# A change to a kernel

A Trainium2 kernel in raw Bass for eight cores. Each change is traced through the code before it is run; then its result is given, and at the end why.

## The inputs

From the reference program:

~~~python
kernel_name = 'mk_macaron_d1_jaxref_4096_d1529a'
def setup_inputs(seed: int = 0):
    np.random.seed(seed)
    _w = jnp.asarray
    def _L0_attn_setup():
        import jax, jax.numpy as jnp
        import numpy as np
        BH = 32
        BW = 32
        key = jax.random.key(seed)
        k1, k2, k3, k4 = jax.random.split(key, 4)
        B, S, K, N = (2, 2048, 4096, 4096)
        data = jax.random.normal(k1, (B, S, K), dtype=jnp.float32)
        weight = jax.random.normal(k2, (N, K), dtype=jnp.float32) * 0.02
        bias = jax.random.normal(k3, (N,), dtype=jnp.float32) * 0.02
        Nb, Kb = (N // BH, K // BW)
        block_on = jax.random.uniform(k4, (Nb, Kb)) < 0.3
        mask = jnp.repeat(jnp.repeat(block_on, BH, axis=0), BW, axis=1).astype(jnp.int32)
        return {'data': data, 'mask': mask, 'weight': weight, 'bias': bias}
    _L0_attn_in = _L0_attn_setup()
    def _L0_ffn_setup():
        import jax, jax.numpy as jnp
        import numpy as np
        O, G, GS = (4096, 32, 128)
        I = G * GS
        B, S = (2, 2048)
        key = jax.random.key(seed)
        k1, k2, k3, k4, k5 = jax.random.split(key, 5)
        x = jax.random.normal(k1, (B, S, I), dtype=jnp.float32)
        qweight = jax.random.randint(k2, (O, G, GS), 0, 16, dtype=jnp.int32)
        scales = jax.random.uniform(k3, (O, G, 1), dtype=jnp.float32) * 0.05 + 0.001
        scaled_zeros = jax.random.normal(k4, (O, G, 1), dtype=jnp.float32) * 0.05
        bias = jax.random.normal(k5, (O,), dtype=jnp.float32) * 0.02
        return {'x': x, 'qweight': qweight, 'scales': scales, 'scaled_zeros': scaled_zeros, 'bias': bias}
    _L0_ffn_in = _L0_ffn_setup()
    _d = {
        "L0_attn_data": _L0_attn_in["data"],
        "L0_attn_mask": _L0_attn_in["mask"],
        "L0_attn_weight": _L0_attn_in["weight"],
        "L0_attn_bias": _L0_attn_in["bias"],
        "L0_ffn_qweight": _L0_ffn_in["qweight"],
        "L0_ffn_scales": _L0_ffn_in["scales"],
        "L0_ffn_scaled_zeros": _L0_ffn_in["scaled_zeros"],
        "L0_ffn_bias": _L0_ffn_in["bias"],
    }
    _x0 = _d["L0_attn_data"]
    _d["L0_attn_data"] = jax.random.normal(jax.random.fold_in(jax.random.key(seed), 1), (4, 2048, 4096), dtype=_x0.dtype)
    del _x0
    return _d
~~~

## The kernel

This version passes the check below. Lines that stand in the diff are not repeated here, as marked.

~~~python
import ml_dtypes
import numpy as np
from contextlib import ExitStack
import concourse.bass as bass
import concourse.mybir as mybir
from concourse.bass_utils import run_bass_kernel_spmd
F32 = mybir.dt.float32
# ... lines 8 to 14 stand in the diff
D = 4096
TOK = 1024
EPS = 1e-5
NB = 8
NS = 8
NG = 4
# ... lines 21 to 42 stand in the diff
    return before[-1] if before else None
# ... lines 44 to 49 stand in the diff
    qd = nc.dram_tensor("qd", [NS * NG * 4, 128, 1024], I16, kind="ExternalInput").ap()
    wd = nc.dram_tensor("wd", [WTILES, 128, 512], F32, kind="ExternalInput").ap()
    md = nc.dram_tensor("md", [128, 128 * 256], I32, kind="ExternalInput").ap()
    sd = nc.dram_tensor("sd", [32, D], F32, kind="ExternalInput")
    zd = nc.dram_tensor("zd", [32, D], F32, kind="ExternalInput")
    fb = nc.dram_tensor("fb", [1, D], F32, kind="ExternalInput")
    ab = nc.dram_tensor("ab", [1, D], F32, kind="ExternalInput")
    idn = nc.dram_tensor("idn", [128, 128], BF16, kind="ExternalInput").ap()
    y = nc.dram_tensor("y", [TOK, D], F32, kind="ExternalOutput").ap()
    st = ExitStack()
    E = st.enter_context
# ... lines 61 to 67 stand in the diff
    mv = E(nc.sbuf_tensor("mv", [128, 2 * NB], F32))
    istd = E(nc.sbuf_tensor("istd", [128, NB], F32))
# ... lines 70 to 98 stand in the diff
    p_tr = sem("pe_piece_transposed")
    v_prod = sem("v_q_times_scale")
    v_w = sem("v_chunk_dequantized")
    v_wm = sem("v_tile_masked")
    v_ev = sem("v_accumulated")
    v_te = sem("v_piece_copied")
    v_bn = sem("v_bnstats")
    v_agg = sem("v_aggregated")
    v_eps = sem("v_eps")
    v_rcp = sem("v_reciprocal")
    v_neg = sem("v_negmean")
    v_mr = sem("v_mask_summed")
    v_bm = sem("v_blockmask")
    a_istd = sem("a_istd")
# ... lines 113 to 130 stand in the diff
        else:
            eng.wait_ge(p_acc, 7 * (8 * l + s) + t + 1)
    def copied(eng, l, t, k):
# ... lines 134 to 209 stand in the diff
            sc.wait_ge(v_rcp, n)
            sc.activation(istd[:, t:t + 1], mv[:, 2 * t + 1:2 * t + 2], AF.Sqrt).then_inc(a_istd, 1)
            sc.wait_ge(a_istd, n)
            sc.wait_ge(v_neg, n)
# ... lines 214 to 256 stand in the diff
                    copy_transposed(l, t)
                elif t:
# ... lines 259 to 340 stand in the diff
            else:
                v.scalar_tensor_tensor(r, ps[t][:], 0.5, r, ALU.mult, ALU.add).then_inc(v_ev, 1)
        def slab_stats(l, s, t):
            if l:
                v.wait_ge(v_ev, 8 * (8 * (l - 1) + s) + t + 1)
                if s == 0:
                    v.wait_ge(v_agg, 8 * (l - 1) + t + 1)
# ... lines 348 to 437 stand in the diff
                copied(te, l, *tr_before(l, t, k))
            elif l:
# ... lines 440 to 453 stand in the diff
                    copied(te, l, *tr_last(l, t))
            for kk in range(8):
                if t == 0 and kk % 2 == 0:
# ... lines 457 to 464 stand in the diff
                    ins.then_inc(p_acc, 1)
                if tr is not None and kk % 2 == 1:
                    transpose_piece(tr[0], tr[1], kk // 2)
        te.wait_ge(s_id, 16)
        for k in range(4):
# ... lines 470 to 479 stand in the diff
                for t in range(4):
                    block(G, t, (l, t + 2))
                block(G + 1, 0, (l, 6))
                block(G + 1, 1, (l, 7))
                for gg, t0 in ((1, 2), (0, 4), (1, 4)):
                    for t in range(t0, t0 + 2 if t0 == 2 else NB):
# ... lines 486 to 492 stand in the diff
        blk.gpsimd(gpsimd_program)
        blk.vector(vector_program)
        blk.tensor(tensor_program)
    st.close()
    return nc
_CACHE = {}
def _get_nc():
    if "nc" not in _CACHE:
        _CACHE["nc"] = build_nc()
    return _CACHE["nc"]
def kernel(L0_attn_data, L0_attn_mask, L0_attn_weight, L0_attn_bias,
           L0_ffn_qweight, L0_ffn_scales, L0_ffn_scaled_zeros, L0_ffn_bias):
    def by_position(a):
        n = a.shape[0]
        return np.ascontiguousarray(a.reshape(n, 128, 32).transpose(0, 2, 1).reshape(n, D))
    def tiles(w):
        return w.reshape(128, 8, 4, 128, 32).transpose(1, 4, 3, 2, 0).reshape(8, 32, 128, 512)
    x = by_position(np.asarray(L0_attn_data, dtype=np.float32).reshape(8192, D))
    q = tiles(np.asarray(L0_ffn_qweight).reshape(D, D).astype(np.int16))
    qd = np.ascontiguousarray(q.reshape(8, 16, 2, 128, 512).transpose(0, 1, 3, 2, 4).reshape(128, 128, 1024))
    wd = np.ascontiguousarray(tiles(np.asarray(L0_attn_weight, dtype=np.float32)).reshape(256, 128, 512))
    mask = np.asarray(L0_attn_mask).astype(np.int8).reshape(128, 32, 128, 32)
    md = np.ascontiguousarray(mask.transpose(2, 0, 1, 3)).reshape(128, 128 * 1024).view(np.int32)
    sd = by_position(np.asarray(L0_ffn_scales, dtype=np.float32).reshape(D, 32).T)
    zd = by_position(np.asarray(L0_ffn_scaled_zeros, dtype=np.float32).reshape(D, 32).T)
    fb = by_position(np.asarray(L0_ffn_bias, dtype=np.float32).reshape(1, D))
    ab = by_position(np.asarray(L0_attn_bias, dtype=np.float32).reshape(1, D))
    idn = np.eye(128).astype(ml_dtypes.bfloat16)
    common = {"idn": idn, "qd": qd, "wd": wd, "md": md, "sd": sd, "zd": zd, "fb": fb, "ab": ab}
    in_maps = [dict(common, x_in=np.ascontiguousarray(x[TOK * c:TOK * (c + 1)]))
               for c in range(8)]
    nc = _get_nc()
    res = run_bass_kernel_spmd(nc, in_maps, core_ids=list(range(8)))
    out = np.concatenate([np.asarray(res.results[c]["y"]) for c in range(8)], axis=0)
    out = out.reshape(8192, 32, 128).transpose(0, 2, 1).reshape(4, 2048, D)
    return np.ascontiguousarray(out).astype(np.float32)
~~~

## The check

Each version is built for the chip and then run in the instruction-level simulator with its race detector on. The run must end, and the outputs must be finite and agree with the reference within bounds. A version can fail by a data race, a semaphore race, a deadlock, NaN or inf, wrong values, a read of memory that it has not written, or a refusal by the build. The simulator fills memory that was never written with NaN and refuses most reads of bytes that still belong to an earlier tile. The race detector takes semaphore waits and drains, with what follows from them, as order. Queue order serves between TensorE's matmuls and transposes, except in the row-tile case below; on another engine it does not order a compute instruction's write after an earlier compute instruction's read, whatever the distance. It also counts as data races, when nothing orders them, two engines on one PSUM bank and 32-partition quadrant, reads included; two matmuls from different row tiles of one tiling mode into one bank and quadrant; and two Pool instructions in which different Q7 cores both read or both write the same 16 partitions, the cores being counted from each operand's start partition. A wait on an engine's compute instruction covers its earlier compute instructions. Most reads of SBUF or PSUM bytes last written under another tensor's name are refused, padding included.

## Change 1, to the kernel above

~~~diff
--- before.py
+++ after.py
@@ -8,7 +8,6 @@
 BF16 = mybir.dt.bfloat16
 I16 = mybir.dt.int16
 I32 = mybir.dt.int32
-I8 = mybir.dt.int8
 AF = mybir.ActivationFunctionType
 ALU = mybir.AluOpType
 AX = mybir.AxisListType
@@ -21,22 +20,40 @@
 NGRP = 3 * NS * NG
 NMASK = 64
 WTILES = 256
+def ring_slot(G):
+    if G < 3:
+        return G
+    if G < 63:
+        return 2 if G == 31 else (1 - G % 2 if G < 31 else G % 2)
+    return 2 if G == 63 else (1, 0, 2)[(G - 64) % 3]
+def ring_before(G):
+    return max([k for k in range(G) if ring_slot(k) == ring_slot(G)], default=-1)
+DQ_ORDER = ([(G, c) for G in range(30) for c in range(4)] + [(31, 0), (31, 1)]
+            + [(30, c) for c in range(4)] + [(31, 2), (31, 3)]
+            + [(G, c) for G in range(64, NGRP) for c in range(4)])
+DQ_NO = {chunk: n + 1 for n, chunk in enumerate(DQ_ORDER)}
+def q_uses(G, c):
+    return len([1 for k, d in DQ_ORDER[:DQ_NO[G, c]] if d == c and ring_slot(k) == ring_slot(G)])
 def w_slot(i):
-    return i % 3 if i < 16 else (i - 16) % 6
+    return (i - 16) % 6 if 16 <= i < 240 else i % 2
 def w_uses(i):
     return len([k for k in range(i + 1) if w_slot(k) == w_slot(i)])
 def w_before(i):
     return max([k for k in range(i) if w_slot(k) == w_slot(i)], default=-1)
-def by_act(l, k):
-    return k < (2 if l else 1)
+def by_act(l, t, k):
+    return k < 1 if l else t == 7 and k < 2
+def by_pool(l, t, k):
+    return not by_act(l, t, k)
 def copied_by_act(l, t, k):
     return k >= 2 if l else t < 7
+def copied_by_dve(l, t, k):
+    return not copied_by_act(l, t, k)
 def pieces(l, t, k, which):
     return len([1 for n in range(32 * l + 4 * t + k + 1) if which(n // 32, n // 4 % 8, n % 4)])
 def tr_bank(l, t, k):
     if l == 0:
         return 4 + k if t < 4 else t + k % (8 - t)
-    return k + t if t < 2 else 4 + k
+    return k if t < 2 else 4 + k
 def tr_before(l, t, k):
     b = tr_bank(l, t, k)
     before = [(u, m) for u in range(t + 1) for m in range(4) if (u, m) < (t, k) and tr_bank(l, u, m) == b]
@@ -44,6 +61,13 @@
 def tr_last(l, b):
     last = [(u, m) for u in range(8) for m in range(4) if tr_bank(l, u, m) == b]
     return last[-1] if last else None
+def masks_with(G):
+    at = [k for k in range(5, 28) if k % 4]
+    if G not in at:
+        return 0, 0
+    n = at.index(G)
+    first = 4 * n if n < 10 else 40 + 3 * (n - 10)
+    return first, first + (4 if n < 10 else 3)
 def build_nc():
     nc = bass.Bass("TRN2", target_bir_lowering=False, dynamic_dma_scratch_size=256)
     x_in = nc.dram_tensor("x_in", [TOK, D], F32, kind="ExternalInput").ap()
@@ -61,7 +85,7 @@
     R = E(nc.sbuf_tensor("R", [128, NB * D], F32))
     xnT = E(nc.sbuf_tensor("xnT", [128, NB * D], BF16))
     ring = [E(nc.sbuf_tensor(f"ring{i}", [128, 4096], BF16)) for i in range(2)]
-    bias_sb = E(nc.sbuf_tensor("bias_sb", [128, 256], F32))
+    bias_sb = E(nc.sbuf_tensor("bias_sb", [128, 512], BF16))
     stats = E(nc.sbuf_tensor("stats", [128, NB * 48], F32))
     idn_sb = E(nc.sbuf_tensor("idn_sb", [128, 128], BF16))
     bm = E(nc.sbuf_tensor("bm", [128, 128], BF16))
@@ -70,29 +94,28 @@
     nmi = E(nc.sbuf_tensor("nmi", [128, NB], F32))
     stU = ExitStack()
     S4 = stU.enter_context(nc.sbuf_tensor("S4", [128, 512], F32))
-    zf = stU.enter_context(nc.sbuf_tensor("zf", [128, 512], F32))
     Z4 = stU.enter_context(nc.sbuf_tensor("Z4", [128, 512], BF16))
     bmsum = stU.enter_context(nc.sbuf_tensor("bmsum", [128, 128], F32))
     stU.close()
-    wst = [E(nc.sbuf_tensor(f"wst{i}", [128, 512], F32)) for i in range(3)]
-    stX = ExitStack()
-    xnp = [stX.enter_context(nc.sbuf_tensor(f"xnp{i}", [128, 1024], BF16)) for i in range(3)]
-    stX.close()
+    wst = [E(nc.sbuf_tensor(f"wst{i}", [128, 512], F32)) for i in range(2)]
+    stC = ExitStack()
+    ring.append(stC.enter_context(nc.sbuf_tensor("ring2", [128, 4096], BF16)))
+    stC.close()
     stM = ExitStack()
-    mk = [stM.enter_context(nc.sbuf_tensor(f"mk{i}", [128, 512], I32)) for i in range(3)]
+    mk = [stM.enter_context(nc.sbuf_tensor(f"mk{i}", [128, 512], I32)) for i in range(4)]
     stM.close()
-    wst += [E(nc.sbuf_tensor(f"wst{i}", [128, 512], F32)) for i in range(3, 6)]
+    wst += [E(nc.sbuf_tensor(f"wst{i}", [128, 512], F32)) for i in range(2, 6)]
     ps = [E(nc.psum_tensor(f"ps{t}", [128, 512], F32)) for t in range(NB)]
     def sem(name):
         return E(nc.semaphore(name))
+    s_id = sem("idn_in")
     s_x = [[sem(f"x_in{t}_{h}") for h in range(2)] for t in range(NB)]
-    s_q = [[sem(f"q_in{r}_{c}") for c in range(4)] for r in range(2)]
+    s_q = [[sem(f"q_in{r}_{c}") for c in range(4)] for r in range(3)]
     s_S = sem("S_in")
-    s_zf = sem("zf_in")
+    s_Z = sem("Z_in")
     s_b = sem("bias_in")
-    s_m = [sem(f"mask_in{i}") for i in range(3)]
+    s_m = [sem(f"mask_in{i}") for i in range(4)]
     s_wt = [sem(f"wt_in{i}") for i in range(6)]
-    s_id = sem("idn_in")
     s_y = sem("y_out")
     p_acc = sem("pe_slab_of_block")
     p_free = sem("pe_chunk_read")
@@ -113,18 +136,18 @@
     a_nmi = sem("a_nmi")
     a_xn = sem("a_piece")
     a_te = sem("a_piece_copied")
-    a_z = sem("a_zeros")
+    a_pf = sem("a_bias_in_bank")
     g_xn = sem("g_piece")
     g_half = sem("g_bias_halved")
-    g_b = sem("g_bias")
+    g_b = sem("g_bias_added")
     def Rap(t, c, n):
         return R[:, t * D + c:t * D + c + n]
+    def piece(t, k):
+        return xnT[:, t * D + 1024 * k:t * D + 1024 * (k + 1)]
     def chunk(G, c):
-        return ring[G % 2][:, 1024 * c:1024 * (c + 1)]
-    def dq_no(G):
-        return G + 1 if G < 32 else 32 if G < 64 else G - 31
-    def z_no(l, s):
-        return s + 1 if l == 0 else 9 + s
+        return ring[ring_slot(G)][:, 1024 * c:1024 * (c + 1)]
+    def slab_no(l, s):
+        return s if l == 0 else 8 + s
     def block_done(eng, l, s, t):
         if t == 7:
             eng.wait_ge(p_free, 16 * (8 * l + s + 1))
@@ -134,76 +157,71 @@
         if copied_by_act(l, t, k):
             eng.wait_ge(a_te, pieces(l, t, k, copied_by_act))
         else:
-            eng.wait_ge(v_te, pieces(l, t, k, lambda *a: not copied_by_act(*a)))
+            eng.wait_ge(v_te, pieces(l, t, k, copied_by_dve))
     def normalized(eng, l, t, k):
-        if by_act(l, k):
-            eng.wait_ge(a_xn, pieces(l, t, k, lambda a, b, c: by_act(a, c)))
+        if by_act(l, t, k):
+            eng.wait_ge(a_xn, pieces(l, t, k, by_act))
         else:
-            eng.wait_ge(g_xn, pieces(l, t, k, lambda a, b, c: not by_act(a, c)))
+            eng.wait_ge(g_xn, pieces(l, t, k, by_pool))
     def sync_program(sy):
         def load_scales(l, s):
             if l or s:
-                sy.wait_ge(v_w, 4 * dq_no(32 * l + 4 * s - 1))
+                sy.wait_ge(v_w, 16 * slab_no(l, s))
             if l == 2 and s == 0:
                 sy.wait_ge(v_wm, WTILES)
             sy.dma_start(out=S4[:], in_=bass.AP(sd, 512 * s, [[D, 32], [0, 4], [1, 512]])).then_inc(s_S, 16)
-        def load_zeros(l, s):
-            if l or s:
-                sy.wait_ge(a_z, z_no(l, s) - 1)
-            if l == 2 and s == 0:
-                sy.wait_ge(v_wm, WTILES)
-            sy.dma_start(out=zf[:], in_=bass.AP(zd, 512 * s, [[D, 32], [0, 4], [1, 512]])).then_inc(s_zf, 16)
-        def load_q(G):
-            for c in range(4):
-                if G >= 2:
-                    sy.wait_ge(p_free, 4 * (G - 2) + c + 1)
+        def load_q(G, c0, c1):
+            for c in range(c0, c1):
+                if ring_before(G) >= 0:
+                    sy.wait_ge(p_free, 4 * ring_before(G) + c + 1)
+                if G == 31:
+                    sy.wait_ge(v_mr, NMASK)
                 sy.dma_start(out=chunk(G, c).bitcast(I16),
-                             in_=qd[4 * (G % 32) + c]).then_inc(s_q[G % 2][c], 16)
+                             in_=qd[4 * (G % 32) + c]).then_inc(s_q[ring_slot(G)][c], 16)
+        def load_mask(m):
+            if m >= 4:
+                sy.wait_ge(v_mr, m - 3)
+            else:
+                sy.wait_ge(p_free, 12)
+            sy.dma_start(out=mk[m % 4][:], in_=md[:, 512 * m:512 * (m + 1)]).then_inc(s_m[m % 4], 16)
         def load_wt(G):
             for i in range(8 * (G - 32), 8 * (G - 32) + 8):
-                if i < 3:
+                if w_before(i) >= 0:
+                    sy.wait_ge(v_wm, w_before(i) + 1)
+                elif w_slot(i) >= 2:
+                    sy.wait_ge(p_free, 4 * 32)
+                else:
                     sy.wait_ge(v_w, 4 * 32)
                     sy.wait_ge(v_bm, 1)
-                elif 16 <= i < 22 and w_slot(i) >= 3:
-                    sy.wait_ge(p_tr, 64)
-                else:
-                    sy.wait_ge(v_wm, w_before(i) + 1)
                 sy.dma_start(out=wst[w_slot(i)][:], in_=wd[i]).then_inc(s_wt[w_slot(i)], 16)
-        def load_bias(l, s, h):
-            n = 16 * l + 2 * s + h
-            if n:
-                sy.wait_ge(g_b, 8 * n)
-            b = ab if l == 1 else fb
-            sy.dma_start(out=bias_sb[:],
-                         in_=bass.AP(b, 512 * s + 256 * h, [[0, 128], [1, 256]])).then_inc(s_b, 16)
         def load_x(t):
             for h in range(2):
                 sy.dma_start(out=Rap(t, 2048 * h, 2048),
                              in_=x_in[128 * t:128 * (t + 1), 2048 * h:2048 * (h + 1)]).then_inc(s_x[t][h], 16)
+        load_q(0, 0, 1)
+        load_scales(0, 0)
+        load_q(0, 1, 4)
+        load_x(0)
         sy.dma_start(out=idn_sb[:], in_=idn).then_inc(s_id, 16)
-        load_scales(0, 0)
-        load_zeros(0, 0)
-        load_q(0)
-        load_x(0)
-        load_q(1)
+        load_q(1, 0, 4)
         for t in range(1, NB):
             load_x(t)
-        load_bias(0, 0, 0)
-        load_zeros(0, 1)
-        for G in range(2, NGRP):
-            l, s, g = G // 32, (G // 4) % 8, G % 4
-            if l != 1 and g == 0:
-                load_scales(l, s)
-                if l == 2 and s == 0:
-                    load_zeros(l, s)
-            if l == 1:
-                load_wt(G)
-            else:
-                load_q(G)
-            if g % 2 == 0:
-                load_bias(l, s, g // 2)
-            if l != 1 and g == 1 and s < 7:
-                load_zeros(l, s + 1)
+        load_q(2, 0, 4)
+        for G in range(3, 30):
+            if G % 4 == 0:
+                load_scales(0, G // 4)
+            load_q(G, 0, 4)
+            for m in range(*masks_with(G)):
+                load_mask(m)
+        load_q(31, 0, 2)
+        load_q(30, 0, 4)
+        load_q(31, 2, 4)
+        for G in range(32, 64):
+            load_wt(G)
+        for G in range(64, NGRP):
+            if G % 4 == 0:
+                load_scales(2, G // 4 % 8)
+            load_q(G, 0, 4)
     def scalar_program(sc):
         def normalize(l, t):
             n = 8 * l + t + 1
@@ -214,43 +232,25 @@
             sc.activation(nmi[:, t:t + 1], mv[:, 2 * t:2 * t + 1], AF.Identity,
                           scale=istd[:, t:t + 1]).then_inc(a_nmi, 1)
             sc.wait_ge(a_nmi, n)
-            if t == 0 and l == 1:
-                sc.wait_ge(v_mr, NMASK)
-            if t == 0 and l == 2:
-                sc.wait_ge(v_wm, WTILES)
             for k in range(4):
-                if not by_act(l, k):
-                    continue
-                i = 32 * l + 4 * t + k
-                if i >= 3:
-                    sc.wait_ge(p_tr, i - 2)
-                sc.activation(xnp[i % 3][:], Rap(t, 1024 * k, 1024), AF.Identity,
-                              scale=istd[:, t:t + 1], bias=nmi[:, t:t + 1]).then_inc(a_xn, 1)
+                if by_act(l, t, k):
+                    sc.activation(piece(t, k), Rap(t, 1024 * k, 1024), AF.Identity,
+                                  scale=istd[:, t:t + 1], bias=nmi[:, t:t + 1]).then_inc(a_xn, 1)
         def copy_transposed(l, t):
             for k in range(4):
-                if not copied_by_act(l, t, k):
-                    continue
-                sc.wait_ge(p_tr, 32 * l + 4 * t + k + 1)
-                sc.activation(xnT[:, t * D + 1024 * k:t * D + 1024 * (k + 1)],
-                              ps[tr_bank(l, t, k)][:].bitcast(BF16), AF.Identity).then_inc(a_te, 1)
-        def cast_zeros(l, s):
-            sc.wait_ge(s_zf, 16 * z_no(l, s))
-            if s:
-                sc.wait_ge(v_w, 4 * dq_no(32 * l + 4 * s - 1))
-            sc.activation(Z4[:], zf[:], AF.Identity).then_inc(a_z, 1)
-        def load_mask(m):
-            if m >= 3:
-                sc.wait_ge(v_mr, m - 2)
-            else:
-                sc.wait_ge(p_tr, 32)
-            sc.dma_start(out=mk[m % 3][:], in_=md[:, 512 * m:512 * (m + 1)]).then_inc(s_m[m % 3], 16)
+                if copied_by_act(l, t, k):
+                    sc.wait_ge(p_tr, 32 * l + 4 * t + k + 1)
+                    sc.activation(piece(t, k), ps[tr_bank(l, t, k)][:].bitcast(BF16),
+                                  AF.Identity).then_inc(a_te, 1)
+        def fill_bank(l, s, t):
+            sc.wait_ge(s_b, 16 * (8 * l + s + 1))
+            sc.wait_ge(v_ev, 8 * (8 * l + s - 1) + t + 1)
+            sc.activation(ps[t][:], bias_sb[:], AF.Identity).then_inc(a_pf, 1)
         def store(s, t):
             sc.wait_ge(v_ev, 8 * (16 + s) + t + 1)
             sc.dma_start(out=y[128 * t:128 * (t + 1), 512 * s:512 * (s + 1)],
                          in_=Rap(t, 512 * s, 512)).then_inc(s_y, 16)
         for l in range(3):
-            if l != 1:
-                cast_zeros(l, 0)
             for t in range(NB):
                 normalize(l, t)
                 if l == 0:
@@ -259,82 +259,85 @@
                     copy_transposed(l, t - 1)
             if l:
                 copy_transposed(l, 7)
-            for s in range(NS):
-                if l == 0:
-                    for m in range(9 * s - 2 if s else 0, min(9 * s + 7, NMASK)):
-                        load_mask(m)
-                if l != 1 and s < 7:
-                    cast_zeros(l, s + 1)
-                if l == 2:
-                    for t in range(NB):
-                        store(s, t)
+            for s in range(1, NS):
+                for t in range(NB):
+                    fill_bank(l, s, t)
+                    if l == 2:
+                        store(s - 1, t)
+        for t in range(NB):
+            store(7, t)
         sc.wait_ge(s_y, 16 * NS * NB)
     def gpsimd_program(g):
+        def load_zeros(l, s):
+            if l or s:
+                g.wait_ge(v_w, 16 * slab_no(l, s))
+            if l == 2 and s == 0:
+                g.wait_ge(v_wm, WTILES)
+            g.dma_start(out=Z4[:], in_=bass.AP(zd, 512 * s, [[D, 32], [0, 4], [1, 512]])).then_inc(s_Z, 16)
+        def load_bias(l, s):
+            if s == 1:
+                g.wait_ge(g_b, 8 * (l + 1))
+            elif l or s:
+                g.wait_ge(a_pf, 56 * l + 8 * (s - 1))
+            b = ab if l == 1 else fb
+            g.dma_start(out=bias_sb[:], in_=bass.AP(b, 512 * s, [[0, 128], [1, 512]])).then_inc(s_b, 16)
         def normalize(l, t):
             g.wait_ge(a_nmi, 8 * l + t + 1)
-            if t == 0 and l == 1:
-                g.wait_ge(v_mr, NMASK)
-            if t == 0 and l == 2:
-                g.wait_ge(v_wm, WTILES)
             for k in range(4):
-                if by_act(l, k):
-                    continue
-                i = 32 * l + 4 * t + k
-                if i >= 3:
-                    g.wait_ge(p_tr, i - 2)
-                g.tensor_scalar(xnp[i % 3][:], Rap(t, 1024 * k, 1024), istd[:, t:t + 1],
-                                nmi[:, t:t + 1], ALU.mult, ALU.add).then_inc(g_xn, 1)
-        def add_bias(l, s, h):
-            g.wait_ge(s_b, 16 * (16 * l + 2 * s + h + 1))
+                if by_pool(l, t, k):
+                    g.tensor_scalar(piece(t, k), Rap(t, 1024 * k, 1024), istd[:, t:t + 1],
+                                    nmi[:, t:t + 1], ALU.mult, ALU.add).then_inc(g_xn, 1)
+        def add_bias(l):
+            g.wait_ge(s_b, 16 * (8 * l + 1))
             if l != 1:
                 g.tensor_scalar_mul(bias_sb[:], bias_sb[:], 0.5).then_inc(g_half, 1)
-                g.wait_ge(g_half, (16 if l == 2 else 0) + 2 * s + h + 1)
+                g.wait_ge(g_half, 2 if l else 1)
             for t in range(NB):
-                if s == 0:
-                    normalized(g, l, t, 1 if l else 0)
-                    normalized(g, l, t, 3)
-                r = Rap(t, 512 * s + 256 * h, 256)
-                g.tensor_tensor(r, bias_sb[:], r, ALU.add).then_inc(g_b, 1)
+                normalized(g, l, t, 0)
+                normalized(g, l, t, 3)
+                g.tensor_tensor(Rap(t, 0, 512), bias_sb[:], Rap(t, 0, 512), ALU.add).then_inc(g_b, 1)
+        load_zeros(0, 0)
+        load_bias(0, 0)
         for l in range(3):
             for t in range(NB):
                 normalize(l, t)
-            for s in range(NS):
-                for h in range(2):
-                    add_bias(l, s, h)
+            add_bias(l)
+            for s in range(1, NS):
+                load_bias(l, s)
+                if l != 1:
+                    load_zeros(l, s)
+            if l < 2:
+                load_bias(l + 1, 0)
+            if l == 1:
+                load_zeros(2, 0)
     def vector_program(v):
-        def dequantize(G, c):
-            l, s = G // 32, (G // 4) % 8
-            n = 4 * (dq_no(G) - 1) + c
-            v.wait_ge(s_q[G % 2][c], 16 * ((dq_no(G) - 1) // 2 + 1))
-            v.wait_ge(s_S, 16 * z_no(l, s))
+        def times_scale(G, c):
+            v.wait_ge(s_q[ring_slot(G)][c], 16 * q_uses(G, c))
+            v.wait_ge(s_S, 16 * (slab_no(G // 32, G // 4 % 8) + 1))
             w = chunk(G, c)
             v.tensor_tensor(w.rearrange("p (a b) -> p a b", a=2),
                             w.bitcast(I16).rearrange("p (a b) -> p a b", a=2),
                             bass.AP(S4, 0, [[512, 128], [0, 2], [1, 512]]), ALU.mult).then_inc(v_prod, 1)
-            v.wait_ge(v_prod, n + 1)
-            v.wait_ge(a_z, z_no(l, s))
-            v.tensor_tensor(w.rearrange("p (a b) -> p a b", a=2),
-                            w.rearrange("p (a b) -> p a b", a=2),
-                            bass.AP(Z4, 0, [[512, 128], [0, 2], [1, 512]]), ALU.add).then_inc(v_w, 1)
-        def mask_weights(G, c):
-            v.wait_ge(p_free, 4 * (G - 2) + c + 1)
-            for h in range(2):
-                i = 8 * (G - 32) + 2 * c + h
-                v.wait_ge(s_wt[w_slot(i)], 16 * w_uses(i))
-                if i == 0:
-                    v.wait_ge(v_bm, 1)
-                w = ring[G % 2][:, 1024 * c + 512 * h:1024 * c + 512 * (h + 1)]
-                v.tensor_tensor(w.rearrange("p (a b) -> p a b", a=4),
-                                wst[w_slot(i)][:].rearrange("p (a b) -> p a b", a=4),
-                                bass.AP(bm, 0, [[128, 128], [0, 4], [1, 128]]), ALU.mult).then_inc(v_wm, 1)
-        def prepare(G, c):
-            if 32 <= G < 64:
-                mask_weights(G, c)
-            else:
-                dequantize(G, c)
+        def plus_zero(G, c):
+            v.wait_ge(v_prod, DQ_NO[G, c])
+            v.wait_ge(s_Z, 16 * (slab_no(G // 32, G // 4 % 8) + 1))
+            w = chunk(G, c).rearrange("p (a b) -> p a b", a=2)
+            v.tensor_tensor(w, w, bass.AP(Z4, 0, [[512, 128], [0, 2], [1, 512]]), ALU.add).then_inc(v_w, 1)
+        def mask_tile(i):
+            G, kk = 32 + i // 8, i % 8
+            if kk % 2 == 0:
+                v.wait_ge(p_free, 4 * ring_before(G) + kk // 2 + 1)
+            v.wait_ge(s_wt[w_slot(i)], 16 * w_uses(i))
+            if i == 0:
+                v.wait_ge(v_bm, 1)
+            w = ring[ring_slot(G)][:, 512 * kk:512 * (kk + 1)]
+            v.tensor_tensor(w.rearrange("p (a b) -> p a b", a=4),
+                            wst[w_slot(i)][:].rearrange("p (a b) -> p a b", a=4),
+                            bass.AP(bm, 0, [[128, 128], [0, 4], [1, 128]]), ALU.mult).then_inc(v_wm, 1)
         def accumulate(l, s, t):
             block_done(v, l, s, t)
-            v.wait_ge(g_b, 16 * (8 * l + s) + 8 + t + 1)
+            if s == 0:
+                v.wait_ge(g_b, 8 * l + t + 1)
             r = Rap(t, 512 * s, 512)
             if l == 1:
                 v.tensor_tensor(r, ps[t][:], r, ALU.add).then_inc(v_ev, 1)
@@ -348,90 +351,176 @@
             else:
                 v.wait_ge(s_x[t][s // 4], 16)
             v.bn_stats(stats[:, 48 * t + 6 * s:48 * t + 6 * s + 6], Rap(t, 512 * s, 512)).then_inc(v_bn, 1)
-        def finish_stats(l, t, bn):
-            n = 8 * l + t + 1
+        def aggregate(l, t, bn):
             v.wait_ge(v_bn, bn)
             if l:
-                v.wait_ge(a_nmi, n - 8)
+                v.wait_ge(a_nmi, 8 * (l - 1) + t + 1)
             v.bn_aggr(mv[:, 2 * t:2 * t + 2], stats[:, 48 * t:48 * t + 48]).then_inc(v_agg, 1)
-            v.wait_ge(v_agg, n)
+        def eps_and_neg(l, t):
+            v.wait_ge(v_agg, 8 * l + t + 1)
             v.tensor_scalar_add(mv[:, 2 * t + 1:2 * t + 2], mv[:, 2 * t + 1:2 * t + 2], EPS).then_inc(v_eps, 1)
             v.tensor_scalar_mul(mv[:, 2 * t:2 * t + 1], mv[:, 2 * t:2 * t + 1], -1.0).then_inc(v_neg, 1)
-            v.wait_ge(v_eps, n)
+        def reciprocal(l, t):
+            v.wait_ge(v_eps, 8 * l + t + 1)
             v.reciprocal(mv[:, 2 * t + 1:2 * t + 2], mv[:, 2 * t + 1:2 * t + 2]).then_inc(v_rcp, 1)
         def sum_mask(m):
-            v.wait_ge(s_m[m % 3], 16 * (m // 3 + 1))
-            v.tensor_reduce(bmsum[:, 2 * m:2 * m + 2], mk[m % 3][:].rearrange("p (a b) -> p a b", a=2),
+            v.wait_ge(s_m[m % 4], 16 * (m // 4 + 1))
+            v.tensor_reduce(bmsum[:, 2 * m:2 * m + 2], mk[m % 4][:].rearrange("p (a b) -> p a b", a=2),
                             AX.X, ALU.add).then_inc(v_mr, 1)
-        def mask_share(s, g):
-            first = 9 * s - 5 + (4 if g == 2 else 0)
-            return max(first, 0), min(max(first + (5 if g == 2 else 4), 0), NMASK)
         def block_mask():
             v.wait_ge(v_mr, NMASK)
             v.tensor_single_scalar(bm[:], bmsum[:], 0.0, ALU.is_gt).then_inc(v_bm, 1)
         def copy_transposed(l, t):
             for k in range(4):
-                if copied_by_act(l, t, k):
-                    continue
-                v.wait_ge(p_tr, 32 * l + 4 * t + k + 1)
-                v.tensor_copy(xnT[:, t * D + 1024 * k:t * D + 1024 * (k + 1)],
-                              ps[tr_bank(l, t, k)][:].bitcast(BF16)).then_inc(v_te, 1)
-        for c in range(4):
-            dequantize(0, c)
+                if copied_by_dve(l, t, k):
+                    v.wait_ge(p_tr, 32 * l + 4 * t + k + 1)
+                    v.tensor_copy(piece(t, k), ps[tr_bank(l, t, k)][:].bitcast(BF16)).then_inc(v_te, 1)
+        def dequantize(G):
+            for c in range(4):
+                times_scale(G, c)
+                if c:
+                    plus_zero(G, c - 1)
+            plus_zero(G, 3)
+        def earlier_stats(G):
+            l, s, g = G // 32, G // 4 % 8, G % 4
+            if s == 0 or l == 2 or g == 3:
+                return []
+            return [(l + 1, s - 1, t) for t in range(3 * g, min(3 * g + 3, 8))]
+        def group_of_ffn(G, now):
+            stat = earlier_stats(now)
+            masks = list(range(*masks_with(G))) if G < 32 else []
+            for c in range(4):
+                times_scale(G, c)
+                if c < len(stat):
+                    slab_stats(*stat[c])
+                if c:
+                    plus_zero(G, c - 1)
+                if c >= 2 and masks:
+                    sum_mask(masks.pop(0))
+            plus_zero(G, 3)
+            for m in masks:
+                sum_mask(m)
+        def last_of_slab(G, now):
+            l, s = now // 32, now // 4 % 8
+            for t in range(4):
+                accumulate(l, s, t)
+                times_scale(G, t)
+                if t:
+                    plus_zero(G, t - 1)
+            plus_zero(G, 3)
+            for t in range(4, NB):
+                accumulate(l, s, t)
+        def last_of_slab_masked(G, now):
+            l, s = now // 32, now // 4 % 8
+            for t in range(NB):
+                accumulate(l, s, t)
+                mask_tile(8 * (G - 32) + t)
+        def boundary(l):
+            def bn(t):
+                return 64 * (l + 1) + 56 + t + 1
+            accumulate(l, 7, 0)
+            slab_stats(l + 1, 7, 0)
+            aggregate(l + 1, 0, bn(0))
+            eps_and_neg(l + 1, 0)
+            reciprocal(l + 1, 0)
+            accumulate(l, 7, 1)
+            slab_stats(l + 1, 7, 1)
+            for t in range(2, NB):
+                accumulate(l, 7, t)
+                aggregate(l + 1, t - 1, bn(t - 1))
+                eps_and_neg(l + 1, t - 1)
+                slab_stats(l + 1, 7, t)
+                reciprocal(l + 1, t - 1)
+                if t == 5:
+                    copy_transposed(l + 1, 0)
+            aggregate(l + 1, 7, bn(7))
+            eps_and_neg(l + 1, 7)
+            reciprocal(l + 1, 7)
+            copy_transposed(l + 1, 1)
+        dequantize(0)
         for t in range(NB):
             for s in range(NS):
                 slab_stats(0, s, t)
-            finish_stats(0, t, 8 * (t + 1))
+            aggregate(0, t, 8 * (t + 1))
+            eps_and_neg(0, t)
+            reciprocal(0, t)
             if t == 0:
-                for c in range(4):
-                    dequantize(1, c)
+                dequantize(1)
         copy_transposed(0, 7)
-        for l in range(3):
-            for s in range(NS):
-                for g in range(3):
-                    G = 32 * l + 4 * s + g
-                    for c in range(4):
-                        if s and l < 2 and (g == 0 or c % 2 == 0):
-                            slab_stats(l + 1, s - 1, c if g == 0 else 2 * g + 2 + c // 2)
-                        if s or g:
-                            prepare(G + 1, c)
-                    if l == 0 and g:
-                        for m in range(*mask_share(s, g)):
-                            sum_mask(m)
-                        if s == 7 and g == 2:
-                            block_mask()
-                G = 32 * l + 4 * s + 3
-                if s < 7:
-                    for t in range(NB):
-                        accumulate(l, s, t)
-                        if t < 4:
-                            prepare(G + 1, t)
-                elif l < 2:
-                    for t in range(NB):
-                        accumulate(l, s, t)
-                        slab_stats(l + 1, s, t)
-                        finish_stats(l + 1, t, 64 * (l + 1) + 56 + t + 1)
-                        if 1 <= t < 3:
-                            prepare(G + 1, 2 * t - 2)
-                            prepare(G + 1, 2 * t - 1)
-                        if t in (5, 6):
-                            copy_transposed(l + 1, t - 5)
-                    for t in range(2, NB):
-                        copy_transposed(l + 1, t)
-                        if 3 <= t < 5:
-                            prepare(G + 2, 2 * t - 6)
-                            prepare(G + 2, 2 * t - 5)
-                else:
-                    for t in range(NB):
-                        accumulate(l, s, t)
+        dequantize(2)
+        for now in range(2, 29):
+            if now % 4 == 3:
+                last_of_slab(now + 1, now)
+            else:
+                group_of_ffn(now + 1, now)
+            if now == 27:
+                block_mask()
+        times_scale(31, 0)
+        for t in range(3, 6):
+            slab_stats(1, 6, t)
+        plus_zero(31, 0)
+        times_scale(31, 1)
+        times_scale(30, 0)
+        plus_zero(31, 1)
+        times_scale(30, 1)
+        plus_zero(30, 0)
+        times_scale(30, 2)
+        plus_zero(30, 1)
+        times_scale(30, 3)
+        plus_zero(30, 2)
+        times_scale(31, 2)
+        plus_zero(30, 3)
+        times_scale(31, 3)
+        plus_zero(31, 2)
+        plus_zero(31, 3)
+        for t in range(6, NB):
+            slab_stats(1, 6, t)
+        for i in range(8):
+            mask_tile(i)
+        boundary(0)
+        for t in range(2, NB):
+            copy_transposed(1, t)
+            if t < 6:
+                mask_tile(2 * t + 4)
+                mask_tile(2 * t + 5)
+        for now in range(33, 61):
+            if now % 4 == 3:
+                last_of_slab_masked(now + 1, now)
+            else:
+                stat = earlier_stats(now)
+                for i in range(8 * (now - 31), 8 * (now - 31) + 8):
+                    mask_tile(i)
+                    if i % 2 and i % 8 // 2 < len(stat):
+                        slab_stats(*stat[i % 8 // 2])
+        for n, (l, s, t) in enumerate(earlier_stats(61)):
+            slab_stats(l, s, t)
+            mask_tile(240 + n)
+        for i in range(243, 256):
+            mask_tile(i)
+        for l, s, t in earlier_stats(62):
+            slab_stats(l, s, t)
+        dequantize(64)
+        boundary(1)
+        for t in range(2, NB):
+            if t < 6:
+                times_scale(65, t - 2)
+            copy_transposed(2, t)
+            if t < 6:
+                plus_zero(65, t - 2)
+        for now in range(64, 94):
+            if now % 4 == 3:
+                last_of_slab(now + 2, now)
+            else:
+                group_of_ffn(now + 2, now)
+        for t in range(NB):
+            accumulate(2, 7, t)
     def tensor_program(te):
         def weights_ready(G, c):
             if 32 <= G < 64:
                 te.wait_ge(v_wm, 8 * (G - 32) + 2 * c + 2)
             else:
-                te.wait_ge(v_w, 4 * (dq_no(G) - 1) + c + 1)
+                te.wait_ge(v_w, DQ_NO[G, c])
         def transpose_piece(l, t, k):
-            i = 32 * l + 4 * t + k
             normalized(te, l, t, k)
             b = tr_bank(l, t, k)
             if tr_before(l, t, k):
@@ -440,14 +529,16 @@
                 te.wait_ge(v_ev, 8 * (8 * l - 1) + b + 1)
             for j in range(8):
                 ins = te.matmul(ps[b][:].bitcast(BF16)[:, 128 * j:128 * (j + 1)],
-                                xnp[i % 3][:, 128 * j:128 * (j + 1)], idn_sb[:],
+                                piece(t, k)[:, 128 * j:128 * (j + 1)], idn_sb[:],
                                 start=True, stop=True, is_transpose=True)
             ins.then_inc(p_tr, 1)
         def block(G, t, tr=None):
-            l, s, g = G // 32, (G // 4) % 8, G % 4
-            if g == 0 and G:
-                te.wait_ge(v_ev, 8 * (8 * l + s - 1) + t + 1)
+            l, s, g = G // 32, G // 4 % 8, G % 4
+            if g == 0 and s:
+                te.wait_ge(a_pf, 56 * l + 8 * (s - 1) + t + 1)
             if g == 0 and s == 0:
+                if l:
+                    te.wait_ge(v_ev, 8 * (8 * l - 1) + t + 1)
                 for k in range(4):
                     copied(te, l, t, k)
                 if tr_last(l, t):
@@ -457,8 +548,8 @@
                     weights_ready(G, kk // 2)
                 k = 8 * g + kk
                 ins = te.matmul(ps[t][:], xnT[:, t * D + 128 * k:t * D + 128 * (k + 1)],
-                                ring[G % 2][:, 512 * kk:512 * (kk + 1)],
-                                start=(k == 0), stop=(k == 31))
+                                ring[ring_slot(G)][:, 512 * kk:512 * (kk + 1)],
+                                start=(k == 0 and s == 0), stop=(k == 31), skip_group_check=True)
                 if t == 7 and kk % 2 == 1:
                     ins.then_inc(p_free, 1)
                 elif k == 31:
@@ -470,10 +561,10 @@
             transpose_piece(0, 0, k)
         for t in range(NB):
             block(0, t)
-            if t < 7:
+            if t < 6:
                 for k in range(4):
                     transpose_piece(0, t + 1, k)
-            block(1, t)
+            block(1, t, (0, 7) if t == 6 else None)
         for l in range(3):
             G = 32 * l
             if l:
@@ -486,7 +577,8 @@
                         block(G + gg, t)
             for G in range(32 * l + 2, 32 * l + 32):
                 for t in range(NB):
-                    block(G, t, (l + 1, t - 6) if G % 32 == 31 and t >= 6 and l < 2 else None)
+                    tr = {5: 0, 7: 1}.get(t) if G % 32 == 31 and l < 2 else None
+                    block(G, t, None if tr is None else (l + 1, tr))
     with nc.Block() as blk:
         blk.sync(sync_program)
         blk.scalar(scalar_program)
~~~

### Trace

1. Diff, hunk by hunk.
 - Helpers: `I8` dropped; `ring_slot`, `ring_before`, `DQ_ORDER`, `q_uses`, new `w_slot`, `by_act`/`by_pool`, `tr_bank`, `masks_with`.
 - Tensors: `bias_sb` becomes [128,512] BF16; `zf` and `xnp` go; `ring2`, four `mk` and `wst2..5` share bytes; `wst0..1` cover `S4`, `Z4`, `bmsum`.
 - Semaphores: `s_q` has 3 rows, `s_Z`, `s_m` has 4, `a_pf` replaces `a_z`.
 - Sync: new load order; zeros and bias leave this queue.
 - Scalar: normalizes into `xnT`; `fill_bank` writes bias into PSUM.
 - GpSimd: loads zeros and bias; adds bias only for slab 0.
 - Vector: dequantize split into `times_scale`/`plus_zero`, new schedule, `boundary`.
 - Tensor: `start` only at s=0; transposes read `piece`; block 0 waits `a_pf`.

2. Does ring slot rotation keep waits right? G=0,1,2 take slots 0,1,2; G=3 takes 0, G=4 takes 1, G=30 takes 1, G=31 takes 2; G=32 takes 0 (before: 29), G=63 takes 2 (before: 31), G=64 takes 1 (before: 61). `sy.wait_ge(p_free, 4 * ring_before(G) + c + 1)` follows the last matmul read of that chunk in each case. For G=31, `q_uses` is 2, matching loads of G=2 and G=31. Closed.

3. Do the bytes of `ring2`, `mk` and `wst2..5` collide? Each set is 8192 bytes per partition. Masks 0..3 wait `p_free` 12, the end of G=2. G=31 waits `v_mr` 64. Tile 18, first in slot 2, waits `p_free` 128, the end of G=31. At the end, tile 248 writes `ring2` over `wst2`, last read for tile 234. Its `s_wt[0]` wait follows a DMA that waited `v_wm` 247, which covers that read. Tile 240 has `w_before` 238. Closed. `wst0`/`wst1` over `S4`/`Z4`/`bmsum`: tiles 0 and 1 wait `v_w` 128 and `v_bm`; the return to `S4` and `Z4` waits `v_wm` 256.

4. Do masks all arrive? `masks_with` has 18 groups from 5 to 27: ten of 4 and eight of 3, in all 64. A mask m waits `v_mr` m-3, so each slot is summed before reuse. `block_mask()` runs at now=27, after G=27's masks at now=26. Closed.

5. Do the dequantize counts agree? Program order near the end of layer 0 is 31/0, 31/1, 30/0..3, 31/2, 31/3, for both `times_scale` and `plus_zero`. This equals `DQ_ORDER`. The wait `v_prod >= DQ_NO` therefore covers the right product, and slab 7 ends at `v_w` 128.

6. Can the boundary deadlock? Block (31,5) transposes tile 0 of the next layer, whose banks 0..3 need accumulations 0..3. Vector performs those, and the tile 0 statistics, before its wait for block 5. Block 7 transposes tile 1, needing tile 0 copied; Vector's copy follows accumulation 5 and precedes accumulation 7. Scalar copies k>=2 of tile 0 after normalizing tile 1, whose statistics come at t=2. No cycle.

7. Is the bias in PSUM added or overwritten? Slab 0's k=0 matmul has `start`, setting the bits of the bank's columns. For s>=1 no matmul has `start`, so all add onto the ACT write. The Trainium skill's page "PSUM — Partial Sum Buffer" states that ScalarE writes leave the bits and a later matmul accumulates where they are set. `fill_bank` waits `v_ev` of slab s-1; block 0 waits `a_pf`. Closed.

8. Is the bias load legal? An F32 source into BF16 `bias_sb` is a cast; it is issued from GpSimd, where the Trainium skill's "DMA: Bandwidth & Descriptors" allows casts.

9. Is `bias_sb` free when each load overwrites it? `block` waits `56 * l + 8 * (s - 1) + t + 1` for fill (l,s,t), so the fills of slab s finish at `a_pf` = 56l + 8s. `load_bias` has `elif l or s: g.wait_ge(a_pf, 56 * l + 8 * (s - 1))`.
 - s=2, l=0: waits 8, slab 1 finished. Right.
 - s=7, l=0: waits 48, slab 6 finished. Right.
 - s=1: waits `g_b` 8(l+1), slab 0's additions finished. Right.
 - s=0, l=1: waits 56 - 8 = 48. The previous user is slab (0,7), whose eight fills are numbers 49 to 56. The count needed is 56.
 - s=0, l=2: waits 104; slab (1,7) finishes at 112.

10. Does another wait supply the missing order? GpSimd's order at the end of layer 0 is `load_bias(0,7)` (waits 48), `load_zeros(0,7)` (waits `v_w` 112), then `load_bias(1,0)` (48, already met). `v_w` 112 is the end of G=27's dequantization, done by Vector at now=26. The fills of slab 7 wait `v_ev` of slab 6, whose accumulations come at now=27. So nothing in that wait follows fill (0,7,0) or the completion of the earlier bias DMA. `normalize(1,t)` and `add_bias(1)` come later on GpSimd and cannot help.

11. What follows? DMA (1,0) writes all of `bias_sb` with no order against the eight ScalarE reads in `fill_bank(0,7,t)`. The DMA page says two DMAs through one queue are not ordered and that the completion semaphore is the only order. With this timing slab 7 would probably take the next layer's bias as well, but that value error is behind the unordered accesses.

12. Ranking. The surest fault is the eight-short wait in `load_bias` at s=0: it holds on every schedule at the first layer change. The unordered second write of `bias_sb` arises when that DMA is issued, before Scalar's wait on `s_b` for slab 7, so a data race is expected ahead of wrong values. The other places traced closed. The forecast is a failure by data race on `bias_sb`.

Verdict before the run: it fails with a data race (chance of passing: 4 in 100).

### Result

The version failed with a data race.

~~~text
RaceCondition: Single-core race (core 0)
READ(bias_sb) without proper synchronization with prior op WRITE(bias_sb) that updates bias_in to 144, but this READ only waited on bias_in >= 128. The prior op is SDMA packets on SWDGE queue 0 (qPoolDynamic) engines 0,1,2,3,4,5,6,7,8,9,10,11,12,13,14,15 (#16 on engine 0).
Prior Instruction I-2256 :  PL DMACopy out=[dt.bfloat16@bias_sb_set:[[512, 128], [1, 512]]] in=[dt.float32@ab_set:[[0, 128], [1, 512]]] queue=qPoolDynamic mode=Copy oob_is_err=True cce_op=AluOpType.bypass single_packet=False ant_dge_precooked=False  update:S[bias_in]+=16
Current Instruction I-1495 : ACT Activation out=[dt.float32@ps0_set:[[512, 128], [1, 512]]] in=[dt.bfloat16@bias_sb_set:[[512, 128], [1, 512]], 0, 1, 0] func=ActivationFunctionType.Identity  update:S[a_bias_in_bank]++1
~~~

## Trying a fix

Step 9 found this fault. The message's earlier write, I-2256 from `ab`, is `load_bias(1, 0)`, which takes `bias_in` to 144. The ACT read is a slab-7 fill waiting for 128. The wait on `a_pf` must be for 56, and for 112 at layer 2.

~~~diff
--- before.py
+++ after.py
@@ -279,5 +279,5 @@
                 g.wait_ge(g_b, 8 * (l + 1))
             elif l or s:
-                g.wait_ge(a_pf, 56 * l + 8 * (s - 1))
+                g.wait_ge(a_pf, 56 * l + 8 * max(s - 1, 0))
             b = ab if l == 1 else fb
             g.dma_start(out=bias_sb[:], in_=bass.AP(b, 512 * s, [[0, 128], [1, 512]])).then_inc(s_b, 16)
~~~

At s = 0 the wait becomes 56 or 112, after all eight slab-7 fills and their `s_b` waits; for s >= 2 it is unchanged. `load_zeros(2, 0)` now stands behind 112, but those fills need only slab-6 accumulations, at now = 59, before Vector's `dequantize(64)`, so no cycle arises. The same count covers both layer changes. The remaining risk is a fault elsewhere in this large change that the first message hid. Chance of passing: 82 in 100.

The patched version passed the check.

The pass confirms that 56 and 112 order the layer-change loads; the version was not run on a chip. It cures the fault: the next layer's bias load is no longer issued before the slab 7 fills have read `bias_sb`. The forecast's "those fills need only slab-6 accumulations" is false: `fill_bank(1, 7, t)` also waits for `s_b` 256. That load waits for `a_pf` 104, so no cycle follows.

## Why change 1 failed

A DMA that rewrites a buffer must be ordered after every read of its old contents; the message reports that this order is missing between a read and a DMA's write. Before the change only GpSimd read `bias_sb`, and `load_bias` waited for `g_b` 8 * n, with n running on across layers. A chip could be harmed: slab 7 could take the next layer's bias, or a mixture (not run).

The trace in hindsight. The forecast was right. Steps 9 and 10 decided it, by the recount of the waits and by showing that no other wait supplies the order. Step 11 named the write against the eight ScalarE reads; the message names one of those reads. Step 12 placed the race at the issue of the second load; the run reported it at the ScalarE read, and named no conflict between the two loads.

The patched version keeps everything else, so its pass settles for the checker the doubts closed in steps 2 to 8, among them the shared bytes, the mask count, the boundary order and the bias placed in PSUM. The value error in step 11 was hedged and was not run.

To carry over. When a single-buffered load is gated by a running count of its readers across layers, evaluate the wait at the first slab of each layer after the first and compare it with the last reader's number, here 56 against 48.
